# A change to a kernel

A Trainium2 kernel in Tile for eight cores. Each change is traced through the code before it is run; then its result is given, and at the end why.

## The inputs

From the reference program:

~~~python
kernel_name = 'mk_recurrent_d1_jaxref_r4_18858b'
~~~

The reference program's inputs, by name, type and shape, before any split over the cores:

~~~text
L0_attn_X: bfloat16 [2, 1024, 512]
L0_attn_W_in: bfloat16 [1536, 512]
L0_attn_b_in: bfloat16 [1536]
L0_attn_W_out: bfloat16 [512, 512]
L0_attn_b_out: bfloat16 [512]
L0_ffn_gate_w: bfloat16 [512, 1536]
L0_ffn_up_w: bfloat16 [512, 1536]
L0_ffn_down_w: bfloat16 [1536, 512]
L0_ffn_gate_scale: bfloat16 [1536]
L0_ffn_up_scale: bfloat16 [1536]
L0_ffn_down_scale: bfloat16 [512]
~~~

## The kernel

This version passes the check below.

~~~python
from contextlib import ExitStack
import numpy as np
import ml_dtypes
import concourse.bass as bass
import concourse.tile as tile
from concourse import mybir
from concourse.libnrt import PhysicalAddress, logical_to_physical_core_id
from concourse.masks import make_identity
from concourse.replica_groups import CoreAddress, get_dma_mask_from_physical
A = mybir.AluOpType
AF = mybir.ActivationFunctionType
DT = mybir.dt
BF, F32, F16, I16 = DT.bfloat16, DT.float32, DT.float16, DT.int16
GROUPS = [list(range(8))]
NI = 12
CH = 256
LOG_ONE = float(2.0**-8 * (1 + 2.0**-13))
RND = float(1.5 * 2.0**30)
def input_shard_spec():
    eight = ("core_a", "core_b", "hbm")
    return {
        "L0_attn_X": ("core_a", ("core_b", "hbm"), None),
        "L0_attn_W_out": (eight, None),
    }
def _tables():
    inv = 1.0 / 10000.0 ** (np.arange(0, 256, 2, dtype=np.float32) / np.float32(256))
    fr = np.arange(1024, dtype=np.float32)[:, None] * inv.astype(np.float32)[None, :]
    cos, sin = np.cos(fr), np.sin(fr)
    c4, s4 = cos.reshape(1024, 4, 1, 32), sin.reshape(1024, 4, 1, 32)
    tok = np.concatenate(
        [
            np.concatenate([c4, c4], axis=2).reshape(1024, 256),
            np.concatenate([-s4, s4], axis=2).reshape(1024, 256),
        ],
        axis=1,
    )
    tok = np.concatenate([tok, tok], axis=0)
    tr = np.stack(
        [
            np.concatenate([cos[j * 256 : j * 256 + 256].T, sin[j * 256 : j * 256 + 256].T], axis=1)
            for j in (0, 1, 2, 3, 0, 1, 2, 3)
        ]
    )
    mask = np.zeros((8, 128, 8, 4), np.float32)
    for r in range(8):
        mask[r, :, (r // 4) * 4 : (r // 4) * 4 + 4, :] = 1.0
    mask = mask.reshape(8, 128, 32)
    return tok.astype(ml_dtypes.bfloat16), tr.astype(ml_dtypes.bfloat16), mask
def kernel(tc: tile.TileContext, ins: dict, outs: list) -> None:
    nc = tc.nc
    V, S, G, T = nc.vector, nc.scalar, nc.gpsimd, nc.tensor
    x_in, w_in, b_in = ins["L0_attn_X"], ins["L0_attn_W_in"], ins["L0_attn_b_in"]
    w_out, b_out = ins["L0_attn_W_out"], ins["L0_attn_b_out"]
    gw, uw, dw = ins["L0_ffn_gate_w"], ins["L0_ffn_up_w"], ins["L0_ffn_down_w"]
    gs, us, ds = ins["L0_ffn_gate_scale"], ins["L0_ffn_up_scale"], ins["L0_ffn_down_scale"]
    out = outs[0]
    tab_tok, tab_tr, tab_mask = _tables()
    d_tok = nc.inline_tensor(tab_tok, name="rope_tok")
    d_tr = nc.inline_tensor(tab_tr, name="rope_tr")
    d_mask = nc.inline_tensor(tab_mask, name="group_mask")
    AC, DV, PL, PE, SP = (mybir.EngineType.Activation, mybir.EngineType.DVE, mybir.EngineType.Pool,
                          mybir.EngineType.PE, mybir.EngineType.SP)
    with (
        tc.tile_pool(name="c", bufs=1) as c,
        tc.tile_pool(name="wk", bufs=3) as wk,
        tc.tile_pool(name="w2", bufs=2) as w2,
        tc.tile_pool(name="pgu", bufs=4, space=bass.MemoryType.PSUM) as pgu,
        tc.tile_pool(name="pkv", bufs=4, space=bass.MemoryType.PSUM) as pkv,
        tc.manual_schedule(engines={AC, DV, PE, PL, SP}),
        ExitStack() as stack,
    ):
        wK = c.tile([128, 8, 4, 128], BF, name="wK")
        wQ = c.tile([128, 8, 4, 128], BF, name="wQ")
        aall = c.tile([128, 8, 4], F32, name="aall")
        allo = c.tile([128, 8, 2, 512], BF, name="allo")
        cc = stack.enter_context(
            tc.collective(replica_groups=GROUPS, shared_outs=[wK[:], wQ[:], aall[:], allo[:]], sems=9)
        )
        x = c.tile([128, 2, 512], BF, name="x")
        xv = x_in[0, :, :].rearrange("(m p) d -> p m d", p=128)
        nc.sync.dma_start(out=x[:, 0, :], in_=xv[:, 0, :])
        nc.scalar.dma_start(out=x[:, 1, :], in_=xv[:, 1, :])
        rg = c.tile([128, 6, 4, CH], BF, name="rg")
        ru = c.tile([128, 6, 4, CH], BF, name="ru")
        rd = c.tile([128, 12, 512], BF, name="rd")
        gv = gw[:, :].rearrange("(k p) i -> p k i", p=128)
        uv = uw[:, :].rearrange("(k p) i -> p k i", p=128)
        dv = dw[:, :].rearrange("(t p) e -> p t e", p=128)
        def load_gu(ch, q):
            sl = slice(ch * CH, ch * CH + CH)
            a = q.dma_start(out=rg[:, ch, :, :], in_=gv[:, :, sl])
            q.dma_start(out=ru[:, ch, :, :], in_=uv[:, :, sl])
            return a
        load_gu(0, nc.scalar)
        pid = nc.sync.partition_id()
        wi = c.tile([64, 3, 512], BF, name="wi")
        nc.sync.dma_start(
            out=wi[:], in_=w_in[:, :].rearrange("(t r) e -> r t e", t=3)[bass.ds(pid * 64, 64), :, :]
        )
        ident = c.tile([128, 128], BF, name="ident")
        make_identity(nc, ident[:])
        sc = c.tile([24, 128], BF, name="sc")
        rows = c.tile([1, 512], BF, name="rows")
        nc.gpsimd.dma_start(out=sc[0:12, :], in_=gs[:].rearrange("(t p) -> t p", p=128))
        nc.gpsimd.dma_start(out=sc[12:24, :], in_=us[:].rearrange("(t p) -> t p", p=128))
        nc.gpsimd.dma_start(out=rows[:], in_=b_in[0:512].unsqueeze(0))
        load_gu(1, nc.sync)
        wo = c.tile([64, 512], BF, name="wo")
        nc.sync.dma_start(out=wo[:], in_=w_out[:, :])
        warm = c.tile([128, 512], BF, name="warm")
        V.memset(warm[:], 0.0)
        ones = c.tile([1, 128], BF, name="ones")
        V.memset(ones[:], 1.0)
        mhalf = c.tile([128, 2], F32, name="mhalf")
        V.memset(mhalf[:], -0.5)
        wsil = c.tile([128, 8], BF, name="wsil")
        S.activation(wsil[:], warm[:, 0:8], AF.Silu)
        def bank(shape, pool=pgu, name="gu"):
            p = pool.tile([128, 8, 128], BF, name=name)
            if shape == "bf16":
                return p
            return p[:].bitcast(F32).rearrange("p (a b) c -> p a (b c)", a=2)
        pw = bank("f32", pkv, "kv").rearrange("p a b -> p (a b)")
        def warm_up(n):
            for _ in range(n):
                T.matmul(pw, warm[:, 0:128], warm[:], start=True, stop=True)
        def q1(raw, e):
            h = raw.bitcast(F16)
            if e is S:
                S.activation(h, raw, AF.Copy, scale=LOG_ONE)
            else:
                e.tensor_scalar(h, raw, LOG_ONE, 1.0, A.mult, A.mult)
        def q2(raw):
            V.tensor_scalar(raw.bitcast(I16), raw.bitcast(I16), RND, RND, A.add, A.subtract)
        gr = [rg[:, ch, :, :].rearrange("p k c -> p (k c)") for ch in range(6)]
        ur = [ru[:, ch, :, :].rearrange("p k c -> p (k c)") for ch in range(6)]
        dr = [rd[:, t * 2 : t * 2 + 2, :].rearrange("p t c -> p (t c)") for t in range(6)]
        gq, uq, dq = (t[:].bitcast(F16) for t in (rg, ru, rd))
        st = c.tile([128, 2, 6], F32, name="st")
        mv = c.tile([128, 2, 2], F32, name="mv")
        ve = c.tile([128, 2], F32, name="ve")
        rstd = c.tile([128, 2], F32, name="rstd")
        xn = c.tile([128, 2, 512], BF, name="xn")
        xT = c.tile([128, 4, 256], BF, name="xT")
        def stats(m):
            V.bn_stats(st[:, m, :], x[:, m, :])
            V.bn_aggr(mv[:, m, :], st[:, m, :])
            V.tensor_scalar(ve[:, m : m + 1], mv[:, m, 1:2], 1e-5, None, A.add)
            G.tensor_tensor(rstd[:, m : m + 1], ve[:, m : m + 1], mhalf[:, 0:1], A.pow)
        def normalize(m):
            V.tensor_scalar(xn[:, m, :], x[:, m, :], mv[:, m, 0:1], rstd[:, m : m + 1], A.subtract, A.mult)
        def x_transpose(m):
            p = bank("bf16")
            for k in range(4):
                T.transpose(p[:, k, :], xn[:, m, k * 128 : k * 128 + 128], ident[:])
            V.tensor_copy(xT[:, :, m * 128 : m * 128 + 128], p[:, 0:4, :])
        bkv = c.tile([128, 1024], BF, name="bkv")
        bob = c.tile([128, 512], BF, name="bob")
        dsb = c.tile([128, 512], BF, name="dsb")
        wKs = c.tile([128, 4, 128], BF, name="wKs")
        wQs = c.tile([128, 4, 128], BF, name="wQs")
        def kv_transpose():
            p = bank("bf16", pkv, "kv")
            for k in range(4):
                for t in range(2):
                    T.transpose(p[:, 2 * k + t, 0:64], wi[:, t + 1, k * 128 : k * 128 + 128], ident[0:64, 0:64])
            return S.copy(
                wKs[:].rearrange("p k (t q c) -> p (k t) q c", t=2, q=2),
                p[:, :, 0:64].rearrange("p n (c q) -> p n q c", q=2),
            )
        def qo_transpose():
            p = bank("bf16", pkv, "kv")
            for k in range(4):
                T.transpose(p[:, k, 0:64], wi[:, 0, k * 128 : k * 128 + 128], ident[0:64, 0:64])
                o0 = (k // 2) * 256 + k % 2
                T.transpose(p[:, 4 + k, 0:64], wo[:, o0 : o0 + 255 : 2], ident[0:64, 0:64])
            return p
        def qo_copy(p):
            S.copy(
                wQs[:, :, 0:64].rearrange("p k (q c) -> p k q c", q=2),
                p[:, 0:4, 0:64].rearrange("p k (c q) -> p k q c", q=2),
            )
            return S.copy(wQs[:, :, 64:128], p[:, 4:8, 0:64])
        def share(dst, src, sem, pattern):
            inc = cc.remote_dma_broadcast_einops(dst[:], src[:], remote_sem=cc.sems[sem], repeat=pattern)
            return lambda: cc.wait_inc(cc.sems[sem], inc, acquire=[dst[:]])
        def load_behind(load, ins):
            tc.add_manual_dep(
                load.ins, ins.ins.name,
                mybir.DependencyInfo(mybir.DependencyClass.Sync, mybir.DependencyReason.DATA),
                reason="loads behind the broadcast",
            )
        warm_up(9)
        stats(0)
        stats(1)
        normalize(0)
        q1(gr[0], V)
        q1(ur[0], S)
        normalize(1)
        x_transpose(0)
        sent_kv = kv_transpose()
        q2(gr[0])
        x_transpose(1)
        warm_up(2)
        q2(ur[0])
        wait_kv = share(wK, wKs, 6, "R p k c -> S p R k c")
        p = bank("bf16", pkv, "kv")
        T.transpose(p[:, 0, 0:24], sc[:], ident[0:24, 0:24])
        scol = c.tile([128, 24], F32, name="scol")
        V.tensor_scalar(scol[:], p[:, 0, 0:24], 256.0, None, A.mult)
        bq = c.tile([128, 4], F32, name="bq")
        def bias_q():
            p = bank("f32", pkv, "kv")
            for b in range(4):
                o0 = (b // 2) * 256 + b % 2
                T.matmul(p[:, 0, b : b + 1], rows[:, o0 : o0 + 255 : 2], ones[:, 0:1], start=True, stop=True)
            S.copy(bq[:], p[:, 0, 0:4])
        hT = c.tile([128, NI, 256], BF, name="hT")
        def gate_up(i):
            p = bank("f32")
            for j, w in enumerate((gq, uq)):
                o = i % 2 * 128
                for k in range(4):
                    T.matmul(p[:, j, :], w[:, i // 2, k, o : o + 128], xT[:, k, :], start=(k == 0), stop=(k == 3))
            sl = wk.tile([128, 256], BF, name="sil")
            S.activation(sl[:], p[:, 0, :], AF.Silu, scale=scol[:, i : i + 1])
            if i < 4:
                return p, sl
            ub = wk.tile([128, 256], BF, name="ub")
            S.activation(ub[:], p[:, 1, :], AF.Copy, scale=scol[:, 12 + i : 13 + i])
            return ub, sl
        def fuse(i, t):
            if i < 4:
                V.scalar_tensor_tensor(hT[:, i, :], t[0][:, 1, :], scol[:, 12 + i : 13 + i], t[1][:], A.mult, A.mult)
            else:
                V.tensor_tensor(hT[:, i, :], t[0][:], t[1][:], A.mult)
        def chunk(ch, *q, mid=None):
            a = gate_up(2 * ch)
            for r in q:
                q2(r)
            fuse(2 * ch, a)
            if mid is not None:
                mid()
            b = gate_up(2 * ch + 1)
            fuse(2 * ch + 1, b)
        ctok = c.tile([128, 2, 512], BF, name="ctok")
        ctr = c.tile([128, 512], BF, name="ctr")
        msk = c.tile([128, 32], F32, name="msk")
        bias_kv = nc.sync.dma_start(out=bkv[:], in_=b_in[512:1536].partition_broadcast(128))
        load_behind(bias_kv, sent_kv)
        load_gu(2, nc.sync)
        nc.sync.dma_start(out=ctok[:], in_=d_tok[bass.ds(pid * 256, 256), :].rearrange("(m p) f -> p m f", p=128))
        load_gu(3, nc.sync)
        q1(gr[1], G)
        q1(ur[1], V)
        hold = {}
        def second():
            hold["p"] = qo_transpose()
        chunk(0, gr[1], ur[1], mid=second)
        hold["qo"] = qo_copy(hold["p"])
        wait_qo = share(wQ, wQs, 7, "R p k c -> S p R k c")
        bias_q()
        chunk(1)
        load_behind(
            nc.sync.dma_start(out=ctr[:], in_=d_tr[bass.ds(pid, 1), :, :].rearrange("o p f -> p (o f)")), hold["qo"]
        )
        nc.sync.dma_start(out=msk[:], in_=d_mask[bass.ds(pid, 1), :, :].rearrange("o p f -> p (o f)"))
        load_gu(4, nc.sync)
        load_gu(5, nc.sync)
        for t in range(3):
            nc.sync.dma_start(out=rd[:, t * 4 : t * 4 + 4, :], in_=dv[:, t * 4 : t * 4 + 4, :])
        nc.sync.dma_start(out=bob[:], in_=b_out[:].partition_broadcast(128))
        nc.sync.dma_start(out=dsb[:], in_=ds[:].partition_broadcast(128))
        q1(gr[2], G)
        q1(gr[3], G)
        ssq = c.tile([128, 2], F32, name="ssq")
        P = c.tile([128, 2, 4, 128], BF, name="P")
        Vb = c.tile([128, 2, 512], BF, name="Vb")
        Kb = c.tile([128, 2, 512], BF, name="Kb")
        Kr = c.tile([128, 2, 256], BF, name="Kr")
        bk, bv = (bkv[:, o0 : o0 + 512].rearrange("p (s c q) -> p s q c", s=8, q=2) for o0 in (0, 512))
        def key_value(m, between):
            tk = slice(m * 128, m * 128 + 128)
            pk = bank("f32", pkv, "kv").rearrange("p a b -> p (a b)")
            pv = bank("f32", pkv, "kv").rearrange("p a b -> p (a b)")
            for pt, t in ((pk, 0), (pv, 1)):
                for k in range(4):
                    T.matmul(
                        pt[:], xT[:, k, tk], wK[:, :, k, t * 64 : t * 64 + 64], start=(k == 0), stop=(k == 3)
                    )
            V.tensor_tensor(
                Kb[:, m, :].rearrange("p (s q c) -> p s q c", s=8, q=2),
                pk[:].rearrange("p (s q c) -> p s q c", s=8, q=2), bk, A.add,
            )
            between()
            junk = w2.tile([128, 512], BF, name="junk")
            S.activation(junk[:], Kb[:, m, :], AF.Square, accum_out=ssq[:, m : m + 1])
            t1 = w2.tile([128, 256], BF, name="t1")
            t2 = w2.tile([128, 4, 2, 32], BF, name="t2")
            kr = Kb[:, m, 0:256].rearrange("p (s q c) -> p s q c", s=4, q=2)
            sn = ctok[:, m, 256:512].rearrange("p (s q c) -> p s q c", s=4, q=2)
            V.tensor_tensor(t1[:], Kb[:, m, 0:256], ctok[:, m, 0:256], A.mult)
            V.tensor_tensor(t2[:, :, 0, :], kr[:, :, 1, :], sn[:, :, 0, :], A.mult)
            V.tensor_tensor(t2[:, :, 1, :], kr[:, :, 0, :], sn[:, :, 1, :], A.mult)
            V.tensor_tensor(
                Vb[:, m, :].rearrange("p (s q c) -> p s q c", s=8, q=2),
                pv[:].rearrange("p (s q c) -> p s q c", s=8, q=2), bv, A.add,
            )
            V.tensor_tensor(Kr[:, m, :], t1[:], t2[:].rearrange("p s q c -> p (s q c)"), A.add)
            for h, src in ((1, Kb[:, m, 256:512]), (0, Kr[:, m, :])):
                V.tensor_tensor(
                    P[:, m, 2 * h : 2 * h + 2, :].rearrange("p q (s c) -> p q s c", s=4),
                    src.rearrange("p (s q c) -> p q s c", s=4, q=2),
                    Vb[:, m, h * 256 : h * 256 + 256].rearrange("p (s q c) -> p q s c", s=4, q=2),
                    A.mult,
                )
        def rounding(ch):
            def run():
                q1(ur[ch], V)
                q2(gr[ch])
                q2(ur[ch])
            return run
        wait_kv()
        key_value(0, rounding(2))
        chunk(2)
        rounding(3)()
        wq = c.tile([128, 4, 4, 128], BF, name="wq")
        wait_qo()
        for b in range(4):
            s0, q0 = (b // 2) * 4, (b % 2) * 32
            G.tensor_copy(
                wq[:, b, :, :].rearrange("p k (s c) -> p k s c", s=4),
                wQ[:, s0 : s0 + 4, :, q0 : q0 + 32].rearrange("p s k c -> p k s c"),
            )
        key_value(1, lambda: None)
        rnb = c.tile([128, 2], BF, name="rnb")
        V.tensor_scalar(ssq[:], ssq[:], 1e-24, None, A.max)
        G.tensor_tensor(rnb[:], ssq[:], mhalf[:], A.pow)
        qT = c.tile([128, 2, 256], BF, name="qT")
        qb = c.tile([128, 4, 256], BF, name="qb")
        for b in range(4):
            pq = bank("f32")
            for k in range(4):
                T.matmul(pq[:, 0, :], wq[:, b, k, :], xT[:, k, :], start=(k == 0), stop=(k == 3))
            S.activation(qb[:, b, :], pq[:, 0, :], AF.Identity, bias=bq[:, b : b + 1])
        acp = c.tile([128, 4], F32, name="acp")
        def a_partial():
            pa = bank("f32", pkv, "kv").rearrange("p a b -> p (a b)")
            for b in range(4):
                for m in range(2):
                    T.matmul(pa[:, b : b + 1], P[:, m, b, :], rnb[:, m : m + 1], start=(m == 0), stop=(m == 1))
            S.copy(acp[:], pa[:, 0:4])
            hold["aall"] = share(aall, acp, 8, "R p f -> S p R f")
        q1(gr[4], G)
        q1(ur[4], S)
        chunk(3, gr[4], ur[4], mid=a_partial)
        q1(gr[5], G)
        q1(dr[0], G)
        q1(dr[1], G)
        q1(dr[3], G)
        xb = c.tile([128, 2, 512], BF, name="xb")
        for m in range(2):
            G.tensor_tensor(xb[:, m, :], xn[:, m, :], bob[:], A.add)
        cosT, sinT = ctr[:, 0:256], ctr[:, 256:512]
        u = [w2.tile([128, 256], BF, name=f"u{j}") for j in range(4)]
        V.tensor_tensor(u[0][:], qb[:, 0, :], cosT, A.mult)
        V.tensor_tensor(u[1][:], qb[:, 1, :], sinT, A.mult)
        V.tensor_tensor(u[2][:], qb[:, 1, :], cosT, A.mult)
        V.tensor_tensor(u[3][:], qb[:, 0, :], sinT, A.mult)
        V.tensor_tensor(qT[:, 0, :], u[0][:], u[1][:], A.subtract)
        V.tensor_tensor(qT[:, 1, :], u[2][:], u[3][:], A.add)
        q1(ur[5], S)
        chunk(4, gr[5], ur[5])
        am = c.tile([128, 32], F32, name="am")
        acol = c.tile([128, 4], F32, name="acol")
        aq = c.tile([128, 4, 256], BF, name="aq")
        hold["aall"]()
        V.tensor_tensor(am[:], aall[:].rearrange("p r c -> p (r c)"), msk[:], A.mult)
        V.tensor_reduce(acol[:], am[:].rearrange("p (r c) -> p c r", r=8), mybir.AxisListType.X, A.add)
        for b in range(4):
            V.tensor_scalar(
                aq[:, b, :], (qT if b < 2 else qb)[:, b, :], acol[:, b : b + 1], None, A.mult
            )
        chunk(5, dr[0], dr[1])
        q1(dr[4], S)
        q1(dr[2], V)
        q2(dr[3])
        q2(dr[2])
        g = c.tile([128, 2, 512], BF, name="g")
        sx = c.tile([128, 2, 512], BF, name="sx")
        o = c.tile([128, 2, 512], BF, name="o")
        def down(m, lo, hi):
            F = bank("f32", pkv, "kv").rearrange("p a b -> p (a b)")
            for i in range(NI):
                T.matmul(
                    F[:, lo:hi], hT[:, i, m * 128 : m * 128 + 128], dq[:, i, lo:hi], start=(i == 0), stop=(i == NI - 1)
                )
            return F
        def project(m):
            s = bank("f32", pkv, "kv").rearrange("p a b -> p (a b)")
            for b in range(4):
                T.matmul(
                    s[:], aq[:, b, m * 128 : m * 128 + 128], wQ[:, :, b, 64:128], start=(b == 0), stop=(b == 3)
                )
            V.tensor_tensor(sx[:, m, :], s[:], xb[:, m, :], A.add)
        def finish(m, F, lo, hi):
            y = w2.tile([128, 512], F32, name="y")
            V.scalar_tensor_tensor(y[:, lo:hi], F[:, lo:hi], 256.0, dsb[:, lo:hi], A.mult, A.mult)
            S.activation(g[:, m, lo:hi], y[:, lo:hi], AF.Silu)
            t = w2.tile([128, 512], BF, name="xg")
            V.tensor_tensor(t[:, lo:hi], sx[:, m, lo:hi], g[:, m, lo:hi], A.mult)
            V.tensor_tensor(o[:, m, lo:hi], t[:, lo:hi], x[:, m, lo:hi], A.add)
        parts = [(m, lo, lo + 256) for m in range(2) for lo in (0, 256)]
        q1(dr[5], V)
        q2(dr[4])
        q2(dr[5])
        project(0)
        project(1)
        for m, lo, hi in parts:
            finish(m, down(m, lo, hi), lo, hi)
        near, far = (1, 4), (4, 8)
        def slot(j, is_far):
            return j if j < 2 else 2 * j - 2 + is_far
        ov = out[:, :, :].rearrange("b s d -> (b s) d").rearrange("(r m p) d -> p r m d", r=8, p=128)
        for arm in tc.SwitchCoreId([mybir.EngineType.Pool, mybir.EngineType.SP], n=128):
            rank = arm.logical % 8
            if rank:
                root = logical_to_physical_core_id(arm.logical - rank, 0)
                to = CoreAddress.from_physical(root)
                mask = get_dma_mask_from_physical(arm.pa.phys, root)
                for j, (m, lo, hi) in enumerate(parts):
                    cc.remote_dma(
                        allo[:, rank, m, lo:hi], o[:, m, lo:hi], remote_sem=cc.sems[slot(j, rank >= 4)],
                        pid=to.pnc, routing_id=to.rid, dma_engine_mask=mask,
                    )
            else:
                cc.wait_entry_barrier(synchronizes=[])
                for j, (m, lo, hi) in enumerate(parts):
                    nc.sync.dma_start(out=ov[:, 0, m, lo:hi], in_=o[:, m, lo:hi])
                    for f, (r0, r1) in enumerate((near, far) if j > 1 else ((1, 8),)):
                        inc = 0
                        for r in range(r0, r1):
                            peer = logical_to_physical_core_id(arm.logical + r, 0)
                            inc += bin(get_dma_mask_from_physical(peer, arm.pa.phys)).count("1")
                        cc.wait_inc(cc.sems[slot(j, f)], inc, acquire=[allo[:, r0:r1, m, lo:hi]])
                        nc.sync.dma_start(out=ov[:, r0:r1, m, lo:hi], in_=allo[:, r0:r1, m, lo:hi])
~~~

## The check

Each version is built for the chip and then run in the instruction-level simulator with its race detector on. The run must end, and the outputs must be finite and agree with the reference within bounds. A version can fail by a data race, a semaphore race, a deadlock, NaN or inf, wrong values, a read of memory that it has not written, or a refusal by the build. The simulator fills memory that was never written with NaN and refuses most reads of bytes that still belong to an earlier tile. Tile gives a tile its slot at its first write; tiles of one tag take their slots in the order in which the code first writes them, while other ready work may be reordered; a deadlock over slots is found when the kernel is built. The race detector takes semaphore waits and drains, with what follows from them, as order. Queue order serves between TensorE's matmuls and transposes, except in the row-tile case below; on another engine it does not order a compute instruction's write after an earlier compute instruction's read, whatever the distance. It also counts as data races, when nothing orders them, two engines on one PSUM bank and 32-partition quadrant, reads included; two matmuls from different row tiles of one tiling mode into one bank and quadrant; and two Pool instructions in which different Q7 cores both read or both write the same 16 partitions, the cores being counted from each operand's start partition. A wait on an engine's compute instruction covers its earlier compute instructions. Most reads of SBUF or PSUM bytes last written under another tensor's name are refused, padding included.

## Change 1, to the kernel above

~~~diff
--- before.py
+++ after.py
@@ -107,6 +107,7 @@
         load_gu(1, nc.sync)
         wo = c.tile([64, 512], BF, name="wo")
         nc.sync.dma_start(out=wo[:], in_=w_out[:, :])
+        load_gu(2, nc.sync)
         warm = c.tile([128, 512], BF, name="warm")
         V.memset(warm[:], 0.0)
         ones = c.tile([1, 128], BF, name="ones")
@@ -138,15 +139,13 @@
         gq, uq, dq = (t[:].bitcast(F16) for t in (rg, ru, rd))
         st = c.tile([128, 2, 6], F32, name="st")
         mv = c.tile([128, 2, 2], F32, name="mv")
-        ve = c.tile([128, 2], F32, name="ve")
         rstd = c.tile([128, 2], F32, name="rstd")
         xn = c.tile([128, 2, 512], BF, name="xn")
         xT = c.tile([128, 4, 256], BF, name="xT")
         def stats(m):
             V.bn_stats(st[:, m, :], x[:, m, :])
             V.bn_aggr(mv[:, m, :], st[:, m, :])
-            V.tensor_scalar(ve[:, m : m + 1], mv[:, m, 1:2], 1e-5, None, A.add)
-            G.tensor_tensor(rstd[:, m : m + 1], ve[:, m : m + 1], mhalf[:, 0:1], A.pow)
+            G.tensor_scalar(rstd[:, m : m + 1], mv[:, m, 1:2], 1e-5, -0.5, A.add, A.pow)
         def normalize(m):
             V.tensor_scalar(xn[:, m, :], x[:, m, :], mv[:, m, 0:1], rstd[:, m : m + 1], A.subtract, A.mult)
         def x_transpose(m):
@@ -246,53 +245,50 @@
         ctok = c.tile([128, 2, 512], BF, name="ctok")
         ctr = c.tile([128, 512], BF, name="ctr")
         msk = c.tile([128, 32], F32, name="msk")
-        bias_kv = nc.sync.dma_start(out=bkv[:], in_=b_in[512:1536].partition_broadcast(128))
-        load_behind(bias_kv, sent_kv)
-        load_gu(2, nc.sync)
+        load_behind(nc.sync.dma_start(out=bkv[:], in_=b_in[512:1536].partition_broadcast(128)), sent_kv)
+        nc.sync.dma_start(out=rg[:, 3, :, :], in_=gv[:, :, 3 * CH : 4 * CH])
         nc.sync.dma_start(out=ctok[:], in_=d_tok[bass.ds(pid * 256, 256), :].rearrange("(m p) f -> p m f", p=128))
-        load_gu(3, nc.sync)
+        nc.sync.dma_start(out=ru[:, 3, :, :], in_=uv[:, :, 3 * CH : 4 * CH])
+        load_gu(4, nc.sync)
         q1(gr[1], G)
         q1(ur[1], V)
         hold = {}
+        chunk(0, gr[1], ur[1])
+        q1(gr[2], G)
+        q1(ur[2], V)
         def second():
-            hold["p"] = qo_transpose()
-        chunk(0, gr[1], ur[1], mid=second)
-        hold["qo"] = qo_copy(hold["p"])
+            hold["qo"] = qo_copy(qo_transpose())
+        chunk(1, gr[2], ur[2], mid=second)
         wait_qo = share(wQ, wQs, 7, "R p k c -> S p R k c")
         bias_q()
-        chunk(1)
         load_behind(
             nc.sync.dma_start(out=ctr[:], in_=d_tr[bass.ds(pid, 1), :, :].rearrange("o p f -> p (o f)")), hold["qo"]
         )
         nc.sync.dma_start(out=msk[:], in_=d_mask[bass.ds(pid, 1), :, :].rearrange("o p f -> p (o f)"))
-        load_gu(4, nc.sync)
         load_gu(5, nc.sync)
-        for t in range(3):
-            nc.sync.dma_start(out=rd[:, t * 4 : t * 4 + 4, :], in_=dv[:, t * 4 : t * 4 + 4, :])
-        nc.sync.dma_start(out=bob[:], in_=b_out[:].partition_broadcast(128))
-        nc.sync.dma_start(out=dsb[:], in_=ds[:].partition_broadcast(128))
-        q1(gr[2], G)
+        nc.sync.dma_start(out=rd[:, 0:4, :], in_=dv[:, 0:4, :])
         q1(gr[3], G)
+        chunk(2)
         ssq = c.tile([128, 2], F32, name="ssq")
         P = c.tile([128, 2, 4, 128], BF, name="P")
         Vb = c.tile([128, 2, 512], BF, name="Vb")
         Kb = c.tile([128, 2, 512], BF, name="Kb")
         Kr = c.tile([128, 2, 256], BF, name="Kr")
         bk, bv = (bkv[:, o0 : o0 + 512].rearrange("p (s c q) -> p s q c", s=8, q=2) for o0 in (0, 512))
-        def key_value(m, between):
+        def kv_matmul(m):
             tk = slice(m * 128, m * 128 + 128)
-            pk = bank("f32", pkv, "kv").rearrange("p a b -> p (a b)")
-            pv = bank("f32", pkv, "kv").rearrange("p a b -> p (a b)")
-            for pt, t in ((pk, 0), (pv, 1)):
+            banks = [bank("f32", pkv, "kv").rearrange("p a b -> p (a b)") for _ in range(2)]
+            for t in range(2):
                 for k in range(4):
                     T.matmul(
-                        pt[:], xT[:, k, tk], wK[:, :, k, t * 64 : t * 64 + 64], start=(k == 0), stop=(k == 3)
+                        banks[t][:], xT[:, k, tk], wK[:, :, k, t * 64 : t * 64 + 64], start=(k == 0), stop=(k == 3)
                     )
+            return banks
+        def key(m, pk):
             V.tensor_tensor(
                 Kb[:, m, :].rearrange("p (s q c) -> p s q c", s=8, q=2),
                 pk[:].rearrange("p (s q c) -> p s q c", s=8, q=2), bk, A.add,
             )
-            between()
             junk = w2.tile([128, 512], BF, name="junk")
             S.activation(junk[:], Kb[:, m, :], AF.Square, accum_out=ssq[:, m : m + 1])
             t1 = w2.tile([128, 256], BF, name="t1")
@@ -302,11 +298,13 @@
             V.tensor_tensor(t1[:], Kb[:, m, 0:256], ctok[:, m, 0:256], A.mult)
             V.tensor_tensor(t2[:, :, 0, :], kr[:, :, 1, :], sn[:, :, 0, :], A.mult)
             V.tensor_tensor(t2[:, :, 1, :], kr[:, :, 0, :], sn[:, :, 1, :], A.mult)
+            return t1, t2
+        def value(m, pv, t):
             V.tensor_tensor(
                 Vb[:, m, :].rearrange("p (s q c) -> p s q c", s=8, q=2),
                 pv[:].rearrange("p (s q c) -> p s q c", s=8, q=2), bv, A.add,
             )
-            V.tensor_tensor(Kr[:, m, :], t1[:], t2[:].rearrange("p s q c -> p (s q c)"), A.add)
+            V.tensor_tensor(Kr[:, m, :], t[0][:], t[1][:].rearrange("p s q c -> p (s q c)"), A.add)
             for h, src in ((1, Kb[:, m, 256:512]), (0, Kr[:, m, :])):
                 V.tensor_tensor(
                     P[:, m, 2 * h : 2 * h + 2, :].rearrange("p q (s c) -> p q s c", s=4),
@@ -314,16 +312,30 @@
                     Vb[:, m, h * 256 : h * 256 + 256].rearrange("p (s q c) -> p q s c", s=4, q=2),
                     A.mult,
                 )
-        def rounding(ch):
-            def run():
-                q1(ur[ch], V)
-                q2(gr[ch])
-                q2(ur[ch])
-            return run
         wait_kv()
-        key_value(0, rounding(2))
-        chunk(2)
-        rounding(3)()
+        kv0 = kv_matmul(0)
+        t0 = key(0, kv0[0])
+        q1(ur[3], V)
+        q2(gr[3])
+        q2(ur[3])
+        value(0, kv0[1], t0)
+        kv1 = kv_matmul(1)
+        q1(gr[4], G)
+        q1(ur[4], S)
+        t1_ = key(1, kv1[0])
+        chunk(3, gr[4], ur[4])
+        value(1, kv1[1], t1_)
+        rnb = c.tile([128, 2], BF, name="rnb")
+        V.tensor_scalar(ssq[:], ssq[:], 1e-24, None, A.max)
+        G.tensor_tensor(rnb[:], ssq[:], mhalf[:], A.pow)
+        acp = c.tile([128, 4], F32, name="acp")
+        def a_partial():
+            pa = bank("f32", pkv, "kv").rearrange("p a b -> p (a b)")
+            for b in range(4):
+                for m in range(2):
+                    T.matmul(pa[:, b : b + 1], P[:, m, b, :], rnb[:, m : m + 1], start=(m == 0), stop=(m == 1))
+            hold["acp"] = S.copy(acp[:], pa[:, 0:4])
+            hold["aall"] = share(aall, acp, 8, "R p f -> S p R f")
         wq = c.tile([128, 4, 4, 128], BF, name="wq")
         wait_qo()
         for b in range(4):
@@ -332,45 +344,37 @@
                 wq[:, b, :, :].rearrange("p k (s c) -> p k s c", s=4),
                 wQ[:, s0 : s0 + 4, :, q0 : q0 + 32].rearrange("p s k c -> p k s c"),
             )
-        key_value(1, lambda: None)
-        rnb = c.tile([128, 2], BF, name="rnb")
-        V.tensor_scalar(ssq[:], ssq[:], 1e-24, None, A.max)
-        G.tensor_tensor(rnb[:], ssq[:], mhalf[:], A.pow)
+        chunk(4)
+        a_partial()
+        load_behind(nc.sync.dma_start(out=rd[:, 4:8, :], in_=dv[:, 4:8, :]), hold["acp"])
+        nc.sync.dma_start(out=rd[:, 8:12, :], in_=dv[:, 8:12, :])
+        nc.sync.dma_start(out=bob[:], in_=b_out[:].partition_broadcast(128))
+        nc.sync.dma_start(out=dsb[:], in_=ds[:].partition_broadcast(128))
         qT = c.tile([128, 2, 256], BF, name="qT")
         qb = c.tile([128, 4, 256], BF, name="qb")
+        q1(gr[5], G)
+        q1(ur[5], V)
+        q2(ur[5])
+        q2(gr[5])
         for b in range(4):
             pq = bank("f32")
             for k in range(4):
                 T.matmul(pq[:, 0, :], wq[:, b, k, :], xT[:, k, :], start=(k == 0), stop=(k == 3))
             S.activation(qb[:, b, :], pq[:, 0, :], AF.Identity, bias=bq[:, b : b + 1])
-        acp = c.tile([128, 4], F32, name="acp")
-        def a_partial():
-            pa = bank("f32", pkv, "kv").rearrange("p a b -> p (a b)")
-            for b in range(4):
-                for m in range(2):
-                    T.matmul(pa[:, b : b + 1], P[:, m, b, :], rnb[:, m : m + 1], start=(m == 0), stop=(m == 1))
-            S.copy(acp[:], pa[:, 0:4])
-            hold["aall"] = share(aall, acp, 8, "R p f -> S p R f")
-        q1(gr[4], G)
-        q1(ur[4], S)
-        chunk(3, gr[4], ur[4], mid=a_partial)
-        q1(gr[5], G)
         q1(dr[0], G)
-        q1(dr[1], G)
-        q1(dr[3], G)
+        q1(dr[2], G)
+        cosT, sinT = ctr[:, 0:256], ctr[:, 256:512]
+        u = [w2.tile([128, 256], BF, name=f"u{j}") for j in range(4)]
+        V.tensor_tensor(u[0][:], qb[:, 0, :], cosT, A.mult)
+        V.tensor_tensor(u[3][:], qb[:, 0, :], sinT, A.mult)
+        V.tensor_tensor(u[1][:], qb[:, 1, :], sinT, A.mult)
+        V.tensor_tensor(u[2][:], qb[:, 1, :], cosT, A.mult)
+        V.tensor_tensor(qT[:, 0, :], u[0][:], u[1][:], A.subtract)
+        V.tensor_tensor(qT[:, 1, :], u[2][:], u[3][:], A.add)
+        q1(dr[1], V)
         xb = c.tile([128, 2, 512], BF, name="xb")
         for m in range(2):
             G.tensor_tensor(xb[:, m, :], xn[:, m, :], bob[:], A.add)
-        cosT, sinT = ctr[:, 0:256], ctr[:, 256:512]
-        u = [w2.tile([128, 256], BF, name=f"u{j}") for j in range(4)]
-        V.tensor_tensor(u[0][:], qb[:, 0, :], cosT, A.mult)
-        V.tensor_tensor(u[1][:], qb[:, 1, :], sinT, A.mult)
-        V.tensor_tensor(u[2][:], qb[:, 1, :], cosT, A.mult)
-        V.tensor_tensor(u[3][:], qb[:, 0, :], sinT, A.mult)
-        V.tensor_tensor(qT[:, 0, :], u[0][:], u[1][:], A.subtract)
-        V.tensor_tensor(qT[:, 1, :], u[2][:], u[3][:], A.add)
-        q1(ur[5], S)
-        chunk(4, gr[5], ur[5])
         am = c.tile([128, 32], F32, name="am")
         acol = c.tile([128, 4], F32, name="acol")
         aq = c.tile([128, 4, 256], BF, name="aq")
@@ -382,10 +386,13 @@
                 aq[:, b, :], (qT if b < 2 else qb)[:, b, :], acol[:, b : b + 1], None, A.mult
             )
         chunk(5, dr[0], dr[1])
+        q1(dr[3], V)
         q1(dr[4], S)
-        q1(dr[2], V)
+        q1(dr[5], V)
+        q2(dr[2])
         q2(dr[3])
-        q2(dr[2])
+        q2(dr[4])
+        q2(dr[5])
         g = c.tile([128, 2, 512], BF, name="g")
         sx = c.tile([128, 2, 512], BF, name="sx")
         o = c.tile([128, 2, 512], BF, name="o")
@@ -411,12 +418,9 @@
             V.tensor_tensor(t[:, lo:hi], sx[:, m, lo:hi], g[:, m, lo:hi], A.mult)
             V.tensor_tensor(o[:, m, lo:hi], t[:, lo:hi], x[:, m, lo:hi], A.add)
         parts = [(m, lo, lo + 256) for m in range(2) for lo in (0, 256)]
-        q1(dr[5], V)
-        q2(dr[4])
-        q2(dr[5])
-        project(0)
-        project(1)
         for m, lo, hi in parts:
+            if lo == 0:
+                project(m)
             finish(m, down(m, lo, hi), lo, hi)
         near, far = (1, 4), (4, 8)
         def slot(j, is_far):
~~~

### Trace

1. The hunks, in order.
 - `load_gu(2, nc.sync)` moves up behind the `wo` load (`rg`/`ru` chunk 2).
 - `ve` goes, and `rstd` now comes from one Pool `tensor_scalar` on `mv` with add and pow.
 - SP loads: chunk 3 is split around `ctok`, chunk 4 moves up, and only `rd[:, 0:4, :]` stays early.
 - Chunk 1 gains q2 of chunk 2 and takes over `second`, which now transposes and copies. `chunk(2)` moves before `wait_kv()`.
 - `key_value` splits into `kv_matmul`, `key` and `value` (tag `kv`, tags `junk`, `t1`, `t2`).
 - `rnb` and `a_partial` move, and `hold["acp"]` is new.
 - The loads of `rd[:, 4:12, :]`, `bob` and `dsb` follow the `acp` copy.
 - The q1/q2 calls for chunks 3 to 5 and `dr` are reassigned, and the `u` order changes.
 - `project(m)` moves into the final loop.

2. Is the new Pool operation legal and fully fed? `G.tensor_scalar(rstd[:, m : m + 1], mv[:, m, 1:2], 1e-5, -0.5, A.add, A.pow)` has fp32 SBUF input and output, [128,1] each, and immediates only. No PSUM is touched, which is what the Trainium skill's PSUM page forbids to GpSimd. `bn_aggr` writes `mv[:, m, :]` before it, and Tile records that dependency. (var + 1e-5)^-0.5 is the same formula as before. Pool already runs a two-op `tensor_scalar` in `q1(gr[1], G)` and a pow in `tensor_tensor`, which shows both pieces. The two together as immediates are not printed elsewhere, so a small doubt remains. `ve` has no other reader; `mhalf` is still read, at [128,2], by the `rnb` pow.

3. Is each weight chunk loaded, scaled and rounded once before its matmul?
 - Chunk 0: q1 on V and S, q2 both, unchanged.
 - Chunk 1: q1 G and V, q2 inside `chunk(0, gr[1], ur[1])`.
 - Chunk 2: q1 G and V, q2 inside `chunk(1, gr[2], ur[2], ...)`, then `chunk(2)`.
 - Chunk 3: q1 `gr[3]` G, q1 `ur[3]` V after `key(0)`, then both q2, then `chunk(3)`.
 - Chunk 4: q1 G and S, q2 inside `chunk(3, gr[4], ur[4])`.
 - Chunk 5: q1 G and V, then `q2(ur[5])`, `q2(gr[5])`, before `chunk(5)`.
 - `dr`: q1 of 0 and 2 on G, 1, 3 and 5 on V, 4 on S; q2 of 0 and 1 inside `chunk(5, dr[0], dr[1])`, q2 of 2 to 5 after.
 All 18 pieces get exactly one of each. `dr[t]` covers `rd` rows 2t and 2t+1: `rd[:, 0:4]` feeds 0 and 1, `4:8` feeds 2 and 3, `8:12` feeds 4 and 5. The load lines appear before the q1 lines in every case, so the values stay the same.

4. Can SP block itself for ever at the new dependency? `load_behind(nc.sync.dma_start(out=rd[:, 4:8, :], ...), hold["acp"])` holds SP until the ScalarE copy in `a_partial`. That copy needs the eight small matmuls, which need `P` and `rnb`. `rnb` needs Pool pow, after `q1(gr[4], G)`; `ssq` needs `key(1)`, which needs `bkv`, `ctok` and `wK`. All their SP loads, chunks 4 and 5 and `rd[:, 0:4]` included, precede the held load. Pool work before the pow is gr 1 to 4 only. Work that needs the held loads (`q1(dr[2], G)`, `xb`, `q1(dr[3], V)`) comes after `a_partial` on every engine. No cycle forms. `hold["acp"]` is set by the call on the preceding line.

5. Do the other moved waits close? `sent_kv` is still ScalarE's `wKs` copy, and `bkv` waits on it. `hold["qo"]` is set inside `second`, run as `mid` of `chunk(1)`; the `ctr` load naming it is written later. `share(wQ, wQs, 7, ...)` follows the copies and `wait_qo()` follows that, still ahead of the `wq` copies and `project`. Semaphore 6 belongs to `wK`, 7 to `wQ`, 8 to `aall`: one share and one wait each, so no wait gains a second source. `hold["aall"]()` stands after `a_partial`. All cores run the same order up to there, and the broadcast of each core precedes its own wait.

6. PSUM slots: tag `kv` has four, tag `gu` four, eight 2 KiB banks in all. `pw` is last used by `warm_up(2)`. The first-write sequence is `pw`, kv transpose, `scol`, bias, qo and so on; the diff makes it qo transpose, bias, then kv0 two, kv1 two. `key(0)` and `value(0)` read kv0's banks before `kv_matmul(1)` is even written. kv1's second bank stays live through `chunk(3)`, which uses only `gu`. `pa` then takes a slot whose readers (`value(0)` or earlier) never wait for `pa`. In the last loop the order is s, F, F, s, F, F: six tiles over four slots, each released by VectorE in that same order. The fifth, a down bank, needs only the first, read by project(0)'s add. No slot cycle.

7. Does V wait on something behind itself around kv1? V runs `key(1)`, then q2 of `gr[4]`/`ur[4]` within `chunk(3)`. `gr[4]` is scaled on Pool, `ur[4]` on ScalarE, both written before and needing only their load. Fuse 6 needs `ub` and `sl` from ScalarE. ScalarE's Square for m=1 needs `Kb` from `key(1)`, already earlier on V. Then `value(1)` reads its bank. The order is acyclic.

8. Buffer rotation: `t1` and `t2` have two slots, used for m=0 and m=1 only. `t[0]` and `t[1]` held across `chunk(3)` for m=1 are untouched, since no third tile of those tags exists. `wk` tags of three slots see `sil` and `ub`, each read by its fuse before two more are written.

9. Races and banks: in `gate_up` ScalarE and VectorE read one bank, but for i < 4 the fuse reads `sl`, ScalarE's output, so the reads are ordered; for i >= 4 only ScalarE reads. Tile tracks the same-bank pairs of two engines. Pool operands all start at partition 0, so each core keeps its own 16 partitions. The swapped `u` lines write four distinct tiles before both `qT` lines. `project(1)` writes `sx[:, 1, :]` ahead of `finish(1, ...)`, and `xb` is written well before on Pool.

10. Weighing: no fault was met in values, waits, slots or ownership. The riskiest new access is the held `rd[:, 4:8, :]` load with everything queued behind it; it closes because `a_partial()` stands directly ahead and depends on none of those loads. The fused Pool pow leaves a little doubt over legality. A pass is forecast.

Verdict before the run: it passes the check (chance of passing: 87 in 100).

### Result

The version was refused by the build.

~~~text
AssertionError: tensor_scalar on nc.gpsimd: op0=add and op1=pow must each be one of bypass, add, subtract, mult, max, min, is_equal, is_gt, is_ge, is_le, is_lt, the Pool engine's TENSOR_SCALAR op set (neuron-cc: NCC_IXCG966 "Instruction engine check failed (Pool)"; a bit-vector op pair is a Vector-engine-only form there, NCC_IBIR766). not_equal and the bit-vector ops run on nc.vector.tensor_scalar; divide, pow, mod and abs_max on neither engine's tensor_scalar
~~~

## Trying a fix

The message says that a `tensor_scalar` on `nc.gpsimd` has op0=add and op1=pow, and that pow is outside the op set printed for Pool. It adds that pow is on neither engine's `tensor_scalar`. The only such line is `G.tensor_scalar(rstd[:, m : m + 1], mv[:, m, 1:2], 1e-5, -0.5, A.add, A.pow)`, which change 1 put in `stats`. Step 2 inferred the pair from mult, mult in `q1` and from pow in `tensor_tensor`; neither supports it. The other Pool `tensor_scalar` calls, all in `q1`, use mult only. A repair can take pow through `tensor_tensor`, as `rnb` does with `mhalf`. Moving the call to VectorE would not help. Splitting it in place on Pool keeps `ve` gone and the add off VectorE.

~~~diff
--- before.py
+++ after.py
@@ -146,5 +146,6 @@
             V.bn_stats(st[:, m, :], x[:, m, :])
             V.bn_aggr(mv[:, m, :], st[:, m, :])
-            G.tensor_scalar(rstd[:, m : m + 1], mv[:, m, 1:2], 1e-5, -0.5, A.add, A.pow)
+            G.tensor_scalar(rstd[:, m : m + 1], mv[:, m, 1:2], 1e-5, None, A.add)
+            G.tensor_tensor(rstd[:, m : m + 1], rstd[:, m : m + 1], mhalf[:, 0:1], A.pow)
         def normalize(m):
             V.tensor_scalar(xn[:, m, :], x[:, m, :], mv[:, m, 0:1], rstd[:, m : m + 1], A.subtract, A.mult)
~~~

Add is in the printed Pool set, and pow now uses the `tensor_tensor` form that passed before. The in-place pow reads and writes the same [128,1] column, so every Q7 core stays on its own 16 partitions, and Tile orders it after the add. No space is added. Small risks remain in the single-op Pool form and in the reordered loads, banks and waits, which the refusal kept from being run; a recount of the `kv` slots finds no cycle. Chance of passing: 86 in 100.

The patched version passed the check.

The run confirms that the split pair builds and that the patched version, which was not run on a chip, passes the check; it did not test the other hunks one by one. The patch cures the fault. It gives up only the fusion into one instruction: `ve` stays gone and the add stays on Pool. The forecast's two risks, the single-op Pool form and the reordered work, did not show.

## Why change 1 failed

The rule comes from the build's message: what Pool's `tensor_scalar` may apply is a fixed set, and an op that another Pool instruction takes is not thereby in it. Before the change the add ran in a VectorE `tensor_scalar`, and the power in `G.tensor_tensor` with its exponent -0.5 held in the tensor `mhalf`, so neither form was refused.

On a chip. The build refuses this version, so no program exists and nothing reaches a chip.

The trace in hindsight. Step 2 went wrong. It set out to check the new Pool operation and passed it on two examples, of which it says "which shows both pieces". It assumed that an op allowed in one Pool instruction is allowed in another. A memset -0.5 tensor and a separate `ve` add, where one line with two immediates would do, hinted that the short form was unavailable. The step named the doubt, yet it and step 10 left it as small.

Step 6 misstates the old order of the tag `kv`: before the change `second` ran inside `chunk(0, gr[1], ur[1], mid=second)` and `bias_q()` came after it, so the qo transpose already preceded the bias and the diff does not swap them. Its conclusion does not rest on that. Step 4 says that Pool's work before the `rnb` pow is "gr 1 to 4 only", but the `rstd` operations of `stats(0)` and `stats(1)` stand there too; they need none of the held loads, so no cycle follows. The patched version keeps the other hunks and passes, so the check found no second fault in them.

To carry over. When a change moves an op, such as a power, into another instruction, check that op against that instruction's own op set on that engine; a passing instruction of another kind with the same op, such as a `tensor_tensor`, does not show it.
